# A change to a kernel

A Trainium2 kernel in raw Bass. Each change is traced through the code before it is run; then its result is given, and at the end why.

## The inputs

From the reference program:

~~~python
kernel_name = 'mk_gnn_resnorm_d4_gnn_r8_2c1adf'
~~~

The reference program's inputs, by name, type and shape:

~~~text
x: float32 [6250, 128]
src: int32 [106250]
dst: int32 [106250]
edge_attr_128: float32 [106250, 128]
edge_type_4: int32 [106250]
edge_weight: float32 [106250]
L0_gnn_u: float32 [64, 128]
L0_gnn_W1a: float32 [256, 256]
L0_gnn_b1a: float32 [256]
L0_gnn_W1b: float32 [256, 128]
L0_gnn_b1b: float32 [128]
L0_gnn_W2a: float32 [384, 256]
L0_gnn_b2a: float32 [256]
L0_gnn_W2b: float32 [256, 128]
L0_gnn_b2b: float32 [128]
L1_gnn_W: float32 [128, 128]
L1_gnn_b: float32 [128]
L1_gnn_Wr: float32 [128, 128]
L1_gnn_br: float32 [128]
L1_gnn_gamma: float32 [128]
L1_gnn_beta: float32 [128]
L2_gnn_W: float32 [128, 128]
L2_gnn_b: float32 [128]
L3_gnn_W1: float32 [4, 128, 128]
L3_gnn_root1: float32 [128, 128]
L3_gnn_b1: float32 [128]
L3_gnn_W2: float32 [4, 128, 128]
L3_gnn_root2: float32 [128, 128]
L3_gnn_b2: float32 [128]
~~~

## The kernel

This version passes the check below. Parts that the changes do not touch are left out, as marked.

~~~python
from contextlib import ExitStack
import numpy as np
import concourse.bass as bass
from concourse import mybir
P = 128
N = 6250
E = 106250
F = 128
HID = 256
RELS = 4
U = 4
SLOTS = 4
GE = U * P
ITERS = -(-E // (GE * SLOTS))
GROUPS = ITERS * SLOTS
TILES = GROUPS * U
# ... lines 17 to 22 stand in the diff
NP = CHUNKS * CH
NT = NP // P
SUB = CH // 2
ACC = NP + WIN
PRIME_SLOT = SLOTS
PRIME_BANK = 2
PRIME_PAIR = 4
EPS = 1e-5
F32 = mybir.dt.float32
BF16 = mybir.dt.bfloat16
I32 = mybir.dt.int32
U32 = mybir.dt.uint32
ALU = mybir.AluOpType
ACT = mybir.ActivationFunctionType
AX_X = mybir.AxisListType.X
def gnn(nc, x_rows, x_cols, src, dst, first, etype, eweight, ea_cols, u0, W1a, b1a, W1b, b1b, W2a, b2a, W2b, b2b,
        gW, gb, gWr, gbr, gamma, beta, mW, mb, rW1, rroot1, rb1, rW2, rroot2, rb2, out):
    with ExitStack() as ctx:
        def sb(name, shape, dt=F32):
            return ctx.enter_context(nc.sbuf_tensor(name, shape, dt))
        def sem(name):
            return ctx.enter_context(nc.semaphore(name))
        def sems(name, n):
            return [sem(f"{name}{i}") for i in range(n)]
        tables = [nc.dram_tensor("table_pre", [NP, HID], F32).ap(),
                  nc.dram_tensor("table_gcn", [NP, F], F32).ap(),
                  nc.dram_tensor("table_mean", [NP, F], F32).ap(),
                  nc.dram_tensor("table_rel1", [NP * RELS, F], F32).ap(),
                  nc.dram_tensor("table_rel2", [NP * RELS, F], F32).ap()]
        acc = sb("acc", [P, 3, ACC])
        rest = acc[:, 1, 0:NP]
        X = sb("X", [P, NT, F])
        srci = sb("srci", [P, TILES + SLOTS * U], I32)
        reli = sb("reli", [P, TILES + SLOTS * U], I32)
        dstf = sb("dstf", [P, TILES])
        local = sb("local", [P, TILES])
        src_lo = sb("src_lo", [P, TILES])
        src_hi = sb("src_hi", [P, TILES])
# ... lines 61 to 67 stand in the diff
        iota_b = sb("iota_b", [P, P], BF16)
        ones_b = sb("ones_b", [P, P], BF16)
        zeros_b = sb("zeros_b", [P, P], BF16)
        w1a = sb("w1a", [P, 2, HID])
        w1b = sb("w1b", [P, 2, F])
        w2a = sb("w2a", [P, 3, HID])
        w2b = sb("w2b", [P, 2, F])
        w_gcn = sb("w_gcn", [P, F])
        w_res = sb("w_res", [P, F])
        w_mean = sb("w_mean", [P, F])
        w_rel = [sb("w_rel1", [P, RELS, F]), sb("w_rel2", [P, RELS, F])]
        w_root = [sb("w_root1", [P, F]), sb("w_root2", [P, F])]
        bias = sb("bias", [P, 16])
        B1B, B2A0, B2A1, GB, GBR, GAMMA, BETA, MB, RB1, RB2, U0 = range(11)
        b1a_row = sb("b1a_row", [P, HID])
        b2b_row = sb("b2b_row", [P, F])
        c2 = sb("c2", [P, 2])
        stat = sb("stat", [P, 32])
        MINL, MAXL, SLOW, FAST, STEP, WOFF, EPSC, NMEAN, SSQ, VAR, RSTD, SCALE, SHIFT, WMIN, WMAX, WNEG, RNDS, STDB, WMAXP, WNEGP = range(20)
        roundsi = sb("roundsi", [1, 1], I32)
        dsc = sb("dsc", [P, NT])
        dtmp = sb("dtmp", [P, NT])
        bn = sb("bn", [P, 2, CT, 6])
# ... lines 91 to 95 left out
        def view(at, *shape):
            size = int(np.prod(shape))
            names = "abc"[:len(shape)]
            return work[:, at:at + size].rearrange(
                f"p ({' '.join(names)}) -> p {' '.join(names)}", **dict(zip(names, shape)))
        gat = view(0, SLOTS, U, HID)
        hid = view(4096, SLOTS, U * HID)
        ea = view(8192, SLOTS, GE)
# ... lines 104 to 112 left out
        pre_rows = view(4096, 2, CT, HID)
# ... lines 114 to 119 left out
        staging_a = work[:, 0:TILES].bitcast(I32)
        staging_b = work[:, 1024:1024 + TILES].bitcast(I32)
        staging_c = work[:, 2048:2048 + GROUPS].bitcast(I32)
        staging_d = work[:, 3072:3072 + TILES].bitcast(I32)
        staging_e = work[:, 10240:10240 + TILES]
        bank = [ctx.enter_context(nc.psum_tensor(f"bank{i}", [P, 512], F32)) for i in range(8)]
        HIST = 6
        s_idx, s_param, s_weight = sem("s_idx"), sem("s_param"), sem("s_weight")
        s_const, s_ident, s_prep, s_vote, s_all = sem("s_const"), sem("s_ident"), sem("s_prep"), sem("s_vote"), sem("s_all")
# ... lines 129 to 131 left out
        gathered = [sems(f"gathered{p}_", SLOTS) for p in range(5)]
        hot_ready, seg_done, accumulated = sems("hot_ready", 5), sems("seg_done", 5), sems("accumulated", 5)
# ... lines 134 to 137 left out
        ea_ready = sems("ea_ready", SLOTS)
        pre_done, pre_added, relu_done = sem("pre_done"), sem("pre_added"), sem("relu_done")
        block = ctx.enter_context(nc.Block())
        def chunks(eng, body):
            body(0, 0, False)
            body(1, 1, False)
            with eng.Fori(1, CHUNKS // 2 - 1) as it:
                body(it * 2, 0, False)
                body(it * 2 + 1, 1, False)
# ... lines 147 to 150 left out
        def cols(k, sub=None):
            return bass.ds(k * CH, CH) if sub is None else bass.ds(k * CH + sub * SUB, SUB)
        def node_rows(table, k):
            return table.rearrange("(t p) c -> p t c", p=P)[:, bass.ds(k * CT, CT), :]
# ... lines 155 to 165 left out
        def start_act_loads(act):
            act.dma_start(staging_a, dst).then_inc(s_idx, 16)
            act.dma_start(staging_c, first.partition_broadcast(P)).then_inc(s_idx, 16)
# ... lines 169 to 174 left out
            act.dma_start(bias[:, B2A1:B2A1 + 1], b2a[F:HID].rearrange("(f o) -> f o", o=1)).then_inc(s_param, 16)
# ... lines 176 to 188 left out
        def start_pe(pe):
            pe.wait_ge(s_weight, 32)
            def body(k, s, last):
                pe.wait_ge(xT0_ready[s], (k - s) * 8 + 16)
                if later(k, 1):
                    pe.wait_ge(y_added, k * 3)
                for t in range(CT):
                    mm = pe.matmul(bank[t // 2][:, t % 2 * HID:(t % 2 + 1) * HID], xT0[:, s, t * P:(t + 1) * P],
                                   w1a[:, 0, :], start=True, stop=True)
                mm.then_inc(y_done, 1)
            chunks(pe, body)
        def start_dve_rows(dve):
            dve.wait_ge(s_weight, 32)
            def body(k, s, last):
                for b in range(3):
                    n = 2 if b < 2 else 1
                    dve.wait_ge(y_done, k + 1)
                    if later(k, 2):
                        dve.wait_ge(table_stored[0][s], (k - s) * 8)
                    dve.tensor_tensor(pre_rows[:, s, 2 * b:2 * b + n, :],
                                      bank[b][:, 0:n * HID].rearrange("p (t h) -> p t h", t=n),
                                      b1a_row[:, :].unsqueeze(1).broadcast_to([P, n, HID]), ALU.add).then_inc(y_added, 1)
            chunks(dve, body)
        def start_act_store(act):
            def body(k, s, last):
                act.wait_ge(y_added, k * 3 + 3)
                act.dma_start(node_rows(tables[0], k), pre_rows[:, s, :, :]).then_inc(table_stored[0][s], 16)
            chunks(act, body)
        def start_pool(pool):
            pool.iota(staging_d[:, 0:P], pattern=[[1, P]], base=0, channel_multiplier=0).then_inc(s_const, 1)
            pool.memset(ident[:, :], 0.0).then_inc(s_const, 1)
            pool.memset(ones_b[:, :], 1.0).then_inc(s_const, 1)
            pool.memset(zeros_b[:, :], 0.0).then_inc(s_const, 1)
            pool.memset(acc[:, :, :], 0.0).then_inc(s_const, 1)
            pool.memset(stat[:, EPSC:EPSC + 1], EPS).then_inc(s_const, 1)
            pool.wait_ge(s_const, 2)
            pool.affine_select(out=ident[:, :], in_=ident[:, :], compare_op=ALU.not_equal, fill=1.0, base=0,
                               pattern=[[-1, P]], channel_multiplier=1).then_inc(s_ident, 1)
            pool.wait_ge(s_vote, 3)
            RMAX = bass.bass_isa.ReduceOp.max
            pool.partition_all_reduce(stat[:, SLOW:SLOW + 1], stat[:, MAXL:MAXL + 1], P, RMAX).then_inc(s_all, 1)
            pool.partition_all_reduce(stat[:, WMAX:WMAX + 1], stat[:, WMAXP:WMAXP + 1], P, RMAX).then_inc(s_all, 1)
            pool.partition_all_reduce(stat[:, WNEG:WNEG + 1], stat[:, WNEGP:WNEGP + 1], P, RMAX).then_inc(s_all, 1)
        def start_dve(dve):
            n = [0]
            def done(ins):
                n[0] += 1
                ins.then_inc(s_prep, 1)
                dve.wait_ge(s_prep, n[0])
            dve.wait_ge(s_const, 6)
            done(dve.tensor_copy(iota[:, :], staging_d[:, 0:P]))
            done(dve.tensor_copy(iota_b[:, :], staging_d[:, 0:P]))
            dve.wait_ge(s_idx, 80)
            done(dve.tensor_copy(dstf[:, :], staging_a))
            done(dve.tensor_copy(firstf[:, :], staging_c))
            done(dve.tensor_tensor(local[:, :].rearrange("p (g u) -> p g u", u=U),
                                   dstf[:, :].rearrange("p (g u) -> p g u", u=U),
                                   firstf[:, :].unsqueeze(2).broadcast_to([P, GROUPS, U]), ALU.subtract))
            done(dve.tensor_reduce(stat[:, MINL:MINL + 1], local[:, :], AX_X, ALU.min))
            done(dve.tensor_reduce(stat[:, MAXL:MAXL + 1], local[:, :], AX_X, ALU.max))
            done(dve.tensor_scalar(stat[:, MINL:MINL + 1], stat[:, MINL:MINL + 1], -1.0, None, ALU.mult))
            done(dve.tensor_scalar(stat[:, MAXL:MAXL + 1], stat[:, MAXL:MAXL + 1], 1.0 - WIN, stat[:, MINL:MINL + 1],
                                   ALU.add, ALU.max))
            done(dve.tensor_reduce(stat[:, WMAXP:WMAXP + 1], staging_e, AX_X, ALU.max))
            done(dve.tensor_reduce(stat[:, WMIN:WMIN + 1], staging_e, AX_X, ALU.min))
            done(dve.tensor_scalar(stat[:, WNEGP:WNEGP + 1], stat[:, WMIN:WMIN + 1], -1.0, None, ALU.mult))
            dve.sem_inc(s_vote, 3)
            done(dve.tensor_scalar(reli[:, 0:TILES], srci[:, 0:TILES], 7, None, ALU.logical_shift_right))
            done(dve.tensor_copy(src_hi[:, :], reli[:, 0:TILES]))
            done(dve.tensor_scalar(staging_d, srci[:, 0:TILES], P - 1, None, ALU.bitwise_and))
            done(dve.tensor_copy(src_lo[:, :], staging_d))
            done(dve.scalar_tensor_tensor(reli[:, 0:TILES], srci[:, 0:TILES], float(RELS), staging_b, ALU.mult, ALU.add))
            done(dve.tensor_copy(reli[:, TILES:], reli[:, 0:SLOTS * U]))
            dve.wait_ge(s_all, 3)
            done(dve.tensor_scalar(stat[:, SLOW:SLOW + 1], stat[:, SLOW:SLOW + 1], 0.0, None, ALU.is_gt))
# ... lines 264 to 271 left out
        def load_rounds(eng):
            eng.wait_ge(s_rounds, 1)
            return eng.value_load(roundsi[0:1, 0:1], min_val=1, max_val=WINDOWS)
        def groups(eng, rounds, body, each_round=None):
            with eng.Fori(0, rounds) as r:
                if each_round:
                    each_round(r)
                with eng.Fori(0, ITERS) as it:
                    m = r * ITERS + it
                    body(it, m, m * SLOTS)
        def idx_of(p):
            return reli if p >= 3 else srci
        def pass_act_first(act, p, rounds):
            if p:
                act.wait_ge(idx_ready[p - 1], rounds * GROUPS + SLOTS)
# ... lines 287 to 292 left out
        def next_idx(act, p, it, m, q):
            act.wait_ge(gathered[p][q], (m + 1) * 16 * U)
            act.sem_inc(gate, 1)
            act.copy(slot_idx[:, q, :], idx_of(p)[:, bass.ds((it * SLOTS + SLOTS + q) * U, U)]).then_inc(idx_ready[p], 1)
        def pass_pool(pool, p, rounds):
            width = HID if p == 0 else F
            for s in table_stored[p]:
                pool.wait_ge(s, STORED)
                pool.sem_inc(gate, 1)
            def body(it, m, n):
                for q in range(SLOTS):
                    pool.wait_ge(idx_ready[p], n + q + 1)
                    pool.sem_inc(gate, 1)
                    if p == 0:
                        pool.wait_ge(relu_done, (n + q) * 2 + 2)
                    else:
                        pool.wait_ge(seg_done[p], n + q + 1)
                    pool.sem_inc(gate, 1)
                    for u in range(U):
                        pool.indirect_dma_start(
                            gat[:, q, u, 0:width], None, tables[p],
                            bass.IndirectOffsetOnAxis(ap=slot_idx[:, q, u:u + 1].bitcast(U32), axis=0),
                        ).then_inc(gathered[p][q], 16)
            groups(pool, rounds, body)
        def round_setup(dve, p, r):
            s = setup_step[p]
            dve.wait_ge(s, r * 4 + 1)
            dve.tensor_scalar(base[:, :], firstf[:, :], stat[:, FAST:FAST + 1], stat[:, WOFF:WOFF + 1],
                              ALU.mult, ALU.add).then_inc(s, 1)
            dve.wait_ge(s, r * 4 + 2)
# ... lines 323 to 334 stand in the diff
            ins = dve.tensor_tensor(hot[:, q, :].rearrange("p (u w) -> p u w", u=U),
                                    iota[:, 0:WIN].unsqueeze(1).broadcast_to([P, U, WIN]),
                                    mine.unsqueeze(2).broadcast_to([P, U, WIN]), ALU.is_equal)
            if p == 0:
                dve.tensor_tensor(hot_hi[:, q, :, :], iota[:, 0:NT].unsqueeze(1).broadcast_to([P, U, NT]),
                                  src_hi[:, bass.ds((it * SLOTS + q) * U, U)].unsqueeze(2).broadcast_to([P, U, NT]),
                                  ALU.is_equal)
                for u in range(U):
                    ins = dve.tensor_scalar(hot_lo[:, q, u, :], iota_b[:, :],
                                            src_lo[:, bass.ds((it * SLOTS + q) * U + u, 1)], None, ALU.is_equal)
            ins.then_inc(hot_ready[p], 1)
        def weighted_hot(dve, p, it, n, q):
            dve.wait_ge(seg_done[p], n + q + 1)
            for u in range(U):
                t = (it * SLOTS + q) * U + u
                ins = dve.tensor_scalar(hot[:, q, u * WIN:(u + 1) * WIN], iota[:, 0:WIN], local[:, bass.ds(t, 1)],
                                        ew[:, bass.ds(t, 1)], ALU.is_equal, ALU.mult)
            ins.then_inc(hot_ready[p], 1)
# ... lines 353 to 360 stand in the diff
            dve.sem_inc(accumulated[p], PRIME_BANK)
            dve.memset(stat[:, WOFF:WOFF + 1], 0.0).then_inc(setup_step[p], 1)
            if p == 0:
# ... lines 364 to 396 stand in the diff
            dve.wait_ge(accumulated[p], rounds * GROUPS + PRIME_BANK)
            dve.sem_inc(pass_done[p], 1)
        def segment_sum(pe, p, n, q):
            pe.wait_ge(hot_ready[p], n + q + 1)
            pe.wait_ge(accumulated[p], n + q + 1)
            into = bank[4 + q % 2]
            if p:
                for u in range(U):
                    mm = pe.matmul(into[:, 0:WIN], gat[:, q, u, 0:F], hot[:, q, u * WIN:(u + 1) * WIN],
                                   start=(u == 0), stop=(u == U - 1))
            else:
                for c in range(2):
                    for u in range(U):
                        pe.matmul(into[:, c * WIN:(c + 1) * WIN], hid[:, q, u * HID + c * F:u * HID + (c + 1) * F],
                                  hot[:, q, u * WIN:(u + 1) * WIN], start=(u == 0), stop=(u == U - 1))
                upper = hot[:, q, :].bitcast(BF16).rearrange("p (u w t) -> p u w t", u=U, t=2)
                for u in range(U):
                    pe.matmul(into[:, 2 * WIN:3 * WIN], ones_b[:, :], upper[:, u, :, 1], start=(u == 0), stop=(u == U - 1))
                for u in range(U):
                    mm = pe.matmul(bank[HIST][:, 0:NT], hot_lo[:, q, u, :], hot_hi[:, q, u, :], start=False, stop=False,
                                   skip_group_check=True)
            mm.then_inc(seg_done[p], 1)
        def pass_pe(pe, p, rounds):
            pe.sem_inc(seg_done[p], PRIME_SLOT)
            if p == 0:
                pe.sem_inc(pre_done, 2 * SLOTS)
# ... lines 423 to 450 stand in the diff
            act.preload_act_table(ACT.Relu)
            def body(it, m, n):
                for q in range(SLOTS):
                    for h in range(2):
                        act.wait_ge(pre_added, (n + q) * 2 + h + 1 + PRIME_PAIR)
                        act.wait_ge(seg_done[0], n + q + 1)
                        act.activation(hid[:, q, h * 2 * HID:(h + 1) * 2 * HID],
                                       gat[:, q, 2 * h:2 * h + 2, :].rearrange("p u c -> p (u c)"),
                                       ACT.Relu).then_inc(relu_done, 1)
                    next_idx(act, 0, it, m, q)
            groups(act, rounds, body)
        def pass_act(act, p, rounds):
            def body(it, m, n):
                for q in range(SLOTS):
                    next_idx(act, p, it, m, q)
            groups(act, rounds, body)
        def pass0_sp(sp, rounds):
            def body(it, m, n):
                for q in range(SLOTS):
                    sp.wait_ge(pre_done, (n + q) * 2 + 2)
                    sp.sem_inc(gate, 1)
                    sp.dma_start(ea[:, q, :], ea_cols[:, bass.ds((it * SLOTS + q) * GE, GE)]).then_inc(ea_ready[q], 16)
            groups(sp, rounds, body)
        def norm_stats(dve, step, k, s):
            for j in range(CT):
                ins = dve.bn_stats(bn[:, s, j, :], tsum[:, s, j, :])
            ins.then_inc(step, 1)
            dve.wait_ge(step, k * 4 + 1)
# ... lines 479 to 481 left out
            ins.then_inc(step, 1)
        def norm_root(act, step, root, k, s):
            act.wait_ge(step, k * 4 + 2)
            act.activation(std[:, s * CT:(s + 1) * CT], mv[:, s * CT:(s + 1) * CT, 1], ACT.Sqrt,
                           bias=stat[:, EPSC:EPSC + 1]).then_inc(root, 1)
        def norm_apply(dve, step, root, k, s, to):
            dve.wait_ge(root, k + 1)
            dve.reciprocal(rstd[:, s * CT:(s + 1) * CT], std[:, s * CT:(s + 1) * CT]).then_inc(step, 1)
            dve.wait_ge(step, k * 4 + 3)
# ... lines 491 to 493 left out
            ins.then_inc(step, 1)
        def x_row(k):
            return lambda j: X[:, bass.ds(k * CT + j, 1), :].rearrange("p o f -> p (o f)")
        def two_banks(a, b):
            return ((0, 3, bank[a][:, 0:3 * F]), (3, 2, bank[b][:, 0:2 * F]))
        def turn(pe, tile_of, a, b):
            for t0, n, into in two_banks(a, b):
                for j in range(n):
                    mm = pe.transpose(into[:, j * P:(j + 1) * P], tile_of(t0 + j), ident[:, :])
            return mm
        def xT_tile(s):
            return lambda t: xT[:, s, t * P:(t + 1) * P]
        def add_x(dve, k, s, a, b, done):
            for t0, n, b_ in two_banks(a, b):
                dve.tensor_tensor(tsum[:, s, t0:t0 + n, :], b_.rearrange("p (t f) -> p t f", f=F),
                                  X[:, bass.ds(k * CT + t0, n), :], ALU.add).then_inc(done, 1)
# ... lines 510 to 513 left out
        (n0_mean, n0_agg, n0_aggT, n0_hid, n0_relu, n0_out, n0_step, n0_root, n0_pre, n0_bias, n0_rows, n0_c2, n0_deg,
         n0_sum) = (sem(f"n0_{x}") for x in ("mean", "agg", "aggT", "hid", "relu", "out", "step", "root", "pre", "bias", "rows",
# ... lines 516 to 533 left out
        def node0_pe(pe):
# ... lines 535 to 537 left out
            for c in range(2):
                mm = pe.matmul(bank[7][:, c:c + 1], w2a[:, 2, c * F:(c + 1) * F], bias[:, U0:U0 + 1], start=True, stop=True)
            mm.then_inc(n0_c2, 1)
            def agg(k, s):
# ... lines 542 to 544 left out
                for sub in range(2):
                    for c in range(2):
                        mm = pe.matmul(bank[sub][:, 0:SUB], w1b[:, c, :],
                                       mean[:, s, c * CH + sub * SUB:c * CH + (sub + 1) * SUB], start=(c == 0), stop=(c == 1))
                mm.then_inc(n0_agg, 1)
            def body(k, s, last):
# ... lines 551 to 553 left out
                for c in range(2):
                    for sub in range(2):
                        pe.matmul(bank[2 + 2 * c + sub][:, 0:SUB], w2a[:, 0, c * F:(c + 1) * F],
                                  xT[:, s, sub * SUB:(sub + 1) * SUB], start=True, stop=False)
                pe.wait_ge(n0_aggT, k * 2 + 2)
                for c in range(2):
                    for sub in range(2):
                        mm = pe.matmul(bank[2 + 2 * c + sub][:, 0:SUB], w2a[:, 1, c * F:(c + 1) * F],
                                       aggT[:, s, sub * SUB:(sub + 1) * SUB], start=False, stop=True)
                mm.then_inc(n0_hid, 1)
# ... lines 564 to 570 left out
                for t0, n, into in two_banks(6, 7):
                    for j in range(n):
                        for c in range(2):
                            at = c * CH + (t0 + j) * P
                            mm = pe.matmul(into[:, j * F:(j + 1) * F], h2T[:, s, at:at + P], w2b[:, c, :],
                                           start=(c == 0), stop=(c == 1))
                mm.then_inc(n0_out, 1)
            agg(0, 0)
            chunks(pe, body)
        def node0_act(act):
# ... lines 581 to 584 left out
            def body(k, s, last):
                act.wait_ge(n0_hid, k + 1)
                for c in range(2):
                    for sub in range(2):
                        act.activation(h2T[:, s, c * CH + sub * SUB:c * CH + (sub + 1) * SUB],
                                       bank[2 + 2 * c + sub][:, 0:SUB], ACT.Relu, bias=c2[:, c:c + 1]).then_inc(n0_relu, 1)
                norm_root(act, n0_step, n0_root, k, s)
                act.wait_ge(n0_step, k * 4 + 4)
                if later(k, 2):
                    act.wait_ge(table_stored[1][s], (k - s) * 8)
                act.sem_inc(gate, 1)
                for j in range(CT):
                    ins = act.activation(rows[:, s, j, :], x_row(k)(j), ACT.Copy, scale=dsc[:, bass.ds(k * CT + j, 1)])
                ins.then_inc(n0_rows, 1)
            chunks(act, body)
        def node0_dve(dve):
            dve.wait_ge(s_param, PARAMS)
            dve.wait_ge(n0_c2, 1)
            dve.tensor_tensor(c2[:, :], bank[7][:, 0:2], bias[:, B2A0:B2A1 + 1], ALU.add)
            dve.tensor_scalar(dsc[:, :], bank[HIST][:, 0:NT], 1.0, None, ALU.max).then_inc(n0_deg, 1)
# ... lines 605 to 620 left out
            def body(k, s, last):
                dve.wait_ge(n0_agg, k + 1)
                if later(k, 2):
                    dve.wait_ge(n0_hid, k - 1)
                for sub in range(2):
                    half = slice(sub * SUB, (sub + 1) * SUB)
                    dve.scalar_tensor_tensor(aggT[:, s, half], ratio[:, s, half], bias[:, B1B:B1B + 1], bank[sub][:, 0:SUB],
                                             ALU.mult, ALU.add).then_inc(n0_aggT, 1)
                if not last:
                    means(k + 1, 1 - s)
                dve.wait_ge(n0_out, k + 1)
                add_x(dve, k, s, 6, 7, n0_sum)
                dve.wait_ge(n0_sum, k * 2 + 2)
                dve.tensor_tensor(tsum[:, s, :, :], tsum[:, s, :, :], b2b_row[:, :].unsqueeze(1).broadcast_to([P, CT, F]),
                                  ALU.add).then_inc(n0_bias, 1)
                dve.wait_ge(n0_bias, k + 1)
                norm_stats(dve, n0_step, k, s)
                norm_apply(dve, n0_step, n0_root, k, s, x_row(k))
            means(0, 0)
            chunks(dve, body)
        r1_row, r1_turn, r1_xT, r1_mm, r1_relu = (sem(f"r1_{x}") for x in ("row", "turn", "xT", "mm", "relu"))
        def side1_pe(pe):
            def body(k, s, last):
                pe.wait_ge(r1_row, k + 1)
                if later(k, 1):
                    pe.wait_ge(r1_xT, k * 2)
                turn(pe, lambda t: rows[:, s, t, :], 0, 1).then_inc(r1_turn, 1)
                pe.wait_ge(r1_xT, k * 2 + 2)
                if later(k, 1):
                    pe.wait_ge(r1_relu, k * 2)
                for sub in range(2):
                    mm = pe.matmul(bank[2 + sub][:, 0:SUB], w_res[:, :], xT[:, s, sub * SUB:(sub + 1) * SUB], start=True, stop=True)
                mm.then_inc(r1_mm, 1)
            chunks(pe, body)
        def side1_act(act):
# ... lines 656 to 659 left out
            def body(k, s, last):
                if later(k, 2):
                    act.wait_ge(r1_turn, k - 1)
                    act.sem_inc(gate, 1)
                act.activation(rows[:, s, :, :], X[:, bass.ds(k * CT, CT), :], ACT.Copy).then_inc(r1_row, 1)
                act.wait_ge(r1_turn, k + 1)
                if later(k, 2):
                    act.wait_ge(r1_mm, k - 1)
                for t0, n, b in two_banks(0, 1):
                    act.activation(xT[:, s, t0 * P:(t0 + n) * P], b, ACT.Copy).then_inc(r1_xT, 1)
                act.wait_ge(r1_mm, k + 1)
                act.sem_inc(gate, 1)
                for sub in range(2):
                    act.activation(rest[:, cols(k, sub)], bank[2 + sub][:, 0:SUB], ACT.Relu,
                                   bias=bias[:, GBR:GBR + 1]).then_inc(r1_relu, 1)
            chunks(act, body)
        (n1_rs, n1_mean, n1_mm, n1_relu, n1_y, n1_bn, n1_c, n1_u, n1_turn, n1_sum, n1_step, n1_root, n1_one) = (
            sem(f"n1_{x}") for x in ("rs", "mean", "mm", "relu", "y", "bn", "c", "u", "turn", "sum", "step", "root", "one"))
        def node1_pool(pool):
            clear_sums(pool, 1, n1_mean)
        def node1_act(act):
            act.wait_ge(pass_done[1], 1)
            act.preload_act_table(ACT.Sqrt)
            def body(k, s, last):
                if later(k, 2):
                    act.wait_ge(n1_mean, k - 1)
                    act.sem_inc(gate, 1)
                act.activation(rdeg[:, s, :], acc[:, 2, cols(k)], ACT.Sqrt).then_inc(n1_rs, 1)
                if later(k, 1):
                    after(k - 1, 1 - s)
                if last:
                    after(k, s)
            def after(k, s):
# ... lines 693 to 695 left out
                for sub in range(2):
                    ins = act.activation(aggT[:, s, sub * SUB:(sub + 1) * SUB], bank[2 * s + sub][:, 0:SUB], ACT.Relu,
# ... lines 698 to 708 left out
        def node1_pe(pe):
            pe.wait_ge(pass_done[1], 1)
            def body(k, s, last):
                pe.wait_ge(n1_mean, k + 1)
                if later(k, 2):
                    pe.wait_ge(n1_relu, k - 1)
                for sub in range(2):
                    mm = pe.matmul(bank[2 * s + sub][:, 0:SUB], w_gcn[:, :], mean[:, s, sub * SUB:(sub + 1) * SUB],
                                   start=True, stop=True)
                mm.then_inc(n1_mm, 1)
# ... lines 719 to 731 left out
            def body(k, s, last):
                if not last:
                    scaled(k + 1, 1 - s)
                dve.wait_ge(n1_relu, k + 1)
                dve.tensor_tensor(rest[:, cols(k)], rest[:, cols(k)], aggT[:, s, :], ALU.add).then_inc(n1_y, 1)
# ... lines 737 to 768 left out
        def node1_sp(sp):
            def store(k, s, last):
                sp.wait_ge(n1_step, k * 4 + 4)
                sp.sem_inc(gate, 1)
                sp.dma_start(node_rows(tables[2], k), X[:, bass.ds(k * CT, CT), :]).then_inc(table_stored[2][s], 16)
            chunks(sp, store)
        BY_ACT, BY_DVE = (0, 2), (1, 3, 4)
        class Rel:
            def __init__(self, name):
                self.xT, self.root_mm, self.root, self.mm, self.by_act, self.by_dve = (
                    sem(f"{name}_{x}") for x in ("xT", "root_mm", "root", "mm", "by_act", "by_dve"))
        rel1, rel2 = Rel("rel1"), Rel("rel2")
        def rel_pe(pe, i, rel, k, s, parts):
            pe.wait_ge(rel.xT, k * parts + parts)
            for sub in range(2):
                mm = pe.matmul(bank[sub][:, 0:SUB], w_root[i][:, :], xT[:, s, sub * SUB:(sub + 1) * SUB], start=True, stop=True)
            mm.then_inc(rel.root_mm, 1)
            for t in range(CT):
# ... lines 787 to 791 left out
                pe.matmul(bank[3 + t][:, :], xT[:, s, t * P:(t + 1) * P], w_rel[i][:, :, :].rearrange("p r f -> p (r f)"),
                          start=True, stop=True).then_inc(rel.mm, 1)
        def rel_act(act, p, i, rel, k, s):
            act.wait_ge(rel.root_mm, k + 1)
            act.sem_inc(gate, 1)
            for sub in range(2):
                act.activation(rest[:, cols(k, sub)], bank[sub][:, 0:SUB], ACT.Identity,
# ... lines 799 to 801 left out
            for t in BY_ACT:
                act.wait_ge(rel.mm, k * CT + t + 1)
                act.activation(rel_rows[:, s, t, :], bank[3 + t][:, :], ACT.Copy).then_inc(rel.by_act, 1)
        def rel_dve(dve, p, rel, k, s):
# ... lines 806 to 808 left out
            for t in BY_DVE:
                dve.wait_ge(rel.mm, k * CT + t + 1)
                dve.tensor_copy(rel_rows[:, s, t, :], bank[3 + t][:, :]).then_inc(rel.by_dve, 1)
# ... lines 812 to 820 left out
        (n2_mean, n2_mm, n2_min, n2_relu, n2_exp, n2_u, n2_turn, n2_sum, n2_bn, n2_mv, n2_std, n2_row, n2_turn2, n2_kept) = (
            sem(f"n2_{x}") for x in ("mean", "mm", "min", "relu", "exp", "u", "turn", "sum", "bn", "mv", "std", "row", "turn2",
                                     "kept"))
        def node2_pe(pe):
            pe.wait_ge(pass_done[2], 1)
            def product(k, s):
# ... lines 827 to 830 left out
                for sub in range(2):
                    mm = pe.matmul(bank[2 * s + sub][:, 0:SUB], w_mean[:, :], mean[:, s, sub * SUB:(sub + 1) * SUB],
                                   start=True, stop=True)
                mm.then_inc(n2_mm, 1)
            def body(k, s, last):
                if not last:
                    product(k + 1, 1 - s)
                pe.wait_ge(n2_u, k + 1)
                if later(k, 2):
                    pe.wait_ge(n2_sum, k * 2 - 2)
                turn(pe, xT_tile(s), 4 + 2 * s, 5 + 2 * s).then_inc(n2_turn, 1)
# ... lines 842 to 852 left out
        def node2_act(act):
            act.wait_ge(pass_done[2], 1)
            act.preload_act_table(ACT.Exp)
            def body(k, s, last):
                act.wait_ge(n2_min, k * 2 + 2)
                if later(k, 2):
                    act.wait_ge(n2_u, k - 1)
                for sub in range(2):
                    ins = act.activation(aggT[:, s, sub * SUB:(sub + 1) * SUB], bank[2 * s + sub][:, 0:SUB], ACT.Relu,
                                         bias=bias[:, MB:MB + 1])
                ins.then_inc(n2_relu, 1)
                act.activation(h2T[:, s, CH:2 * CH], h2T[:, s, 0:CH], ACT.Exp).then_inc(n2_exp, 1)
# ... lines 865 to 867 left out
            def relations(k, s, last):
                act.wait_ge(n2_turn2, k + 1)
                if later(k, 2):
                    act.wait_ge(rel1.mm, (k - 1) * CT)
# ... lines 872 to 875 left out
        def node2_dve(dve):
# ... lines 877 to 880 left out
            def tail(k, s):
                dve.wait_ge(n2_turn, k + 1)
                for t0, n, b in two_banks(4 + 2 * s, 5 + 2 * s):
                    x_ = X[:, bass.ds(k * CT + t0, n), :]
# ... lines 885 to 896 left out
                dve.tensor_scalar(mv[:, bass.ds(k * CT, CT), :], mv_slot[:, s, :, :], 1.0, None, ALU.mult).then_inc(n2_mv, 1)
            def body(k, s, last):
                dve.wait_ge(n2_mm, k + 1)
                if later(k, 2):
                    dve.wait_ge(n2_exp, k - 1)
                for sub in range(2):
                    dve.tensor_scalar(h2T[:, s, sub * SUB:(sub + 1) * SUB], bank[2 * s + sub][:, 0:SUB], bias[:, MB:MB + 1], 0.0,
                                      ALU.add, ALU.min).then_inc(n2_min, 1)
                if not last:
                    means(k + 1, 1 - s)
                dve.wait_ge(n2_exp, k + 1)
                if later(k, 2):
                    dve.wait_ge(n2_turn, k - 1)
                dve.scalar_tensor_tensor(xT[:, s, :], h2T[:, s, CH:2 * CH], -1.0, aggT[:, s, :], ALU.add,
                                         ALU.add).then_inc(n2_u, 1)
                if later(k, 1):
                    tail(k - 1, 1 - s)
                if last:
                    tail(k, s)
# ... lines 916 to 920 left out
            def applied(k, s):
# ... lines 922 to 925 left out
                for j in range(CT):
                    t = bass.ds(k * CT + j, 1)
# ... lines 928 to 936 left out
        def node2_pool(pool):
            clear_sums(pool, 2, n2_mean)
            def keep(k, s, last):
                pool.wait_ge(n2_row, k + 1)
                pool.sem_inc(gate, 1)
                pool.tensor_copy(X[:, bass.ds(k * CT, CT), :], rows[:, s, :, :]).then_inc(n2_kept, 1)
# ... lines 943 to 949 left out
            def body(k, s, last):
                if not last:
                    summed(k + 1, 1 - s)
                rel_dve(dve, 4, rel2, k, s)
            summed(0, 0)
            chunks(dve, body)
        def node3_act(act):
            act.wait_ge(pass_done[3], 1)
            def body(k, s, last):
                act.wait_ge(n3_sum, k + 1)
                if later(k, 2):
                    act.wait_ge(rel2.mm, (k - 1) * CT)
                act.activation(xT[:, s, :], h2T[:, s, 0:CH], ACT.Relu).then_inc(rel2.xT, 1)
                rel_act(act, 4, 1, rel2, k, s)
# ... lines 964 to 966 left out
            def body(k, s, last):
                if later(k, 1):
                    pe.wait_ge(rel2.root, k * 2)
                rel_pe(pe, 1, rel2, k, s, 1)
# ... lines 971 to 973 left out
        n4_u, n4_turn, n4_sum, n4_step, n4_root = (sem(f"n4_{x}") for x in ("u", "turn", "sum", "step", "root"))
# ... lines 975 to 980 left out
            def body(k, s, last):
                if not last:
                    summed(k + 1, 1 - s)
                dve.wait_ge(n4_turn, k + 1)
                add_x(dve, k, s, 2 * s, 2 * s + 1, n4_sum)
                dve.wait_ge(n4_sum, k * 2 + 2)
                norm_stats(dve, n4_step, k, s)
                if later(k, 2):
                    dve.wait_ge(out_stored[s], (k - s) * 8)
                    dve.sem_inc(gate, 1)
                norm_apply(dve, n4_step, n4_root, k, s, lambda j: rows[:, s, j, :])
# ... lines 992 to 994 left out
            def body(k, s, last):
                pe.wait_ge(n4_u, k + 1)
                if later(k, 2):
                    pe.wait_ge(n4_sum, k * 2 - 2)
                turn(pe, xT_tile(s), 2 * s, 2 * s + 1).then_inc(n4_turn, 1)
# ... lines 1000 to 1002 left out
            def body(k, s, last):
                norm_root(act, n4_step, n4_root, k, s)
# ... lines 1005 to 1086 left out
def kernel(x, src, dst, edge_attr_128, edge_type_4, edge_weight, **w):
# ... lines 1088 to 1091 left out
    x = np.pad(np.asarray(x), ((0, NP - N), (0, 0)))
# ... lines 1093 to 1095 left out
    arrays = {
# ... lines 1097 to 1100 left out
        "first": dst_pad[::GE],
# ... lines 1102 to 1116 left out
    out = nc.dram_tensor("out", (NP, F), F32, kind="ExternalOutput").ap()
# ... lines 1118 to 1120 left out
~~~

## The check

Each version is built for the chip and then run in the instruction-level simulator with its race detector on. The run must end, and the outputs must be finite and agree with the reference within bounds. A version can fail by a data race, a semaphore race, a deadlock, NaN or inf, wrong values, a read of memory that it has not written, or a refusal by the build. The simulator fills memory that was never written with NaN and refuses most reads of bytes that still belong to an earlier tile.

## Change 1, to the kernel above

~~~diff
--- before.py
+++ after.py
@@ -17,6 +17,7 @@
 EP = TILES * P
 WIN = 64
 WINDOWS = -(-N // WIN)
+LAG = 2
 CT = 5
 CH = CT * P
 CHUNKS = -(-N // (2 * CH)) * 2
@@ -61,7 +62,7 @@
         ew = sb("ew", [P, TILES])
         firstf = sb("firstf", [P, GROUPS])
         base = sb("base", [P, GROUPS])
-        basei = sb("basei", [1, GROUPS], I32)
+        basei = sb("basei", [1, GROUPS + SLOTS], I32)
         slot_idx = sb("slot_idx", [P, SLOTS, U], I32)
         ident = sb("ident", [P, P])
         iota = sb("iota", [P, P])
@@ -323,12 +324,13 @@
             dve.tensor_tensor(local[:, :].rearrange("p (g u) -> p g u", u=U),
                               dstf[:, :].rearrange("p (g u) -> p g u", u=U),
                               base[:, :].unsqueeze(2).broadcast_to([P, GROUPS, U]), ALU.subtract).then_inc(s, 1)
-            dve.tensor_copy(basei[:, :], base[0:1, :]).then_inc(s, 1)
+            dve.tensor_copy(basei[:, LAG:LAG + GROUPS], base[0:1, :]).then_inc(s, 1)
             dve.wait_ge(s, r * 4 + 4)
             dve.tensor_tensor(stat[:, WOFF:WOFF + 1], stat[:, WOFF:WOFF + 1], stat[:, STEP:STEP + 1],
                               ALU.add).then_inc(s, 1)
         def load_bases(dve, it):
-            return [dve.value_load(basei[0:1, bass.ds(it * SLOTS + q, 1)], min_val=0, max_val=NP) for q in range(SLOTS)]
+            return nc.values_load_multi_w_load_instructions(
+                basei[0:1, bass.ds(it * SLOTS, SLOTS)], engines=[mybir.EngineType.DVE], min_val=0, max_val=NP)[1]
         def one_hot(dve, p, it, n, q):
             dve.wait_ge(seg_done[p], n + q + 1)
             mine = local[:, bass.ds((it * SLOTS + q) * U, U)]
@@ -353,8 +355,8 @@
         def accumulate(dve, p, at, n, q):
             planes = 3 if p == 0 else 1
             there = acc[:, 0:planes, bass.ds(at, WIN)]
-            dve.wait_ge(seg_done[p], n + q + 1 + PRIME_SLOT)
-            dve.wait_ge(accumulated[p], n + q + PRIME_BANK)
+            dve.wait_ge(seg_done[p], n + (q + 1 + PRIME_SLOT))
+            dve.wait_ge(accumulated[p], n + (q + PRIME_BANK))
             dve.tensor_tensor(there, there, bank[4 + q % 2][:, 0:planes * WIN].rearrange("p (c w) -> p c w", c=planes),
                               ALU.add).then_inc(accumulated[p], 1)
         def pass_dve(dve, p, rounds):
@@ -364,33 +366,31 @@
                 dve.sem_inc(pre_added, PRIME_PAIR)
             else:
                 dve.wait_ge(acc_zero[p], 1)
-            def body(it, m, n):
+            step = weighted_hot if p >= 3 else one_hot
+            def body(r, it, first=False):
+                m = r * ITERS + it
+                n = m * SLOTS
                 at = load_bases(dve, it)
-                if p == 0:
-                    for q in range(SLOTS):
-                        one_hot(dve, p, it, n, q)
+                for q in range(SLOTS):
+                    step(dve, p, it, n, q)
+                    if not first or q >= LAG:
+                        accumulate(dve, p, at[q], n, q - LAG)
+                    if p == 0:
                         for h in range(2):
                             g = gat[:, q, 2 * h:2 * h + 2, :].rearrange("p u c -> p (u c)")
                             dve.wait_ge(gathered[p][q], (m + 1) * 16 * U)
                             dve.wait_ge(pre_done, (n + q) * 2 + h + 1 + 2 * SLOTS)
                             dve.tensor_tensor(g, g, bank[q % 2 * 2 + h][:, :], ALU.add).then_inc(pre_added, 1)
-                        if q:
-                            accumulate(dve, p, at[q - 1], n, q - 1)
-                    accumulate(dve, p, at[SLOTS - 1], n, SLOTS - 1)
-                else:
-                    for q in range(SLOTS):
-                        (weighted_hot if p >= 3 else one_hot)(dve, p, it, n, q)
-                    for q in range(SLOTS):
-                        accumulate(dve, p, at[q], n, q)
-            def setup(r):
+            with dve.Fori(0, rounds) as r:
                 round_setup(dve, p, r)
                 dve.wait_ge(setup_step[p], r * 4 + 5)
                 dve.sem_inc(gate, 1)
-            with dve.Fori(0, rounds) as r:
-                setup(r)
-                with dve.Fori(0, ITERS) as it:
-                    m = r * ITERS + it
-                    body(it, m, m * SLOTS)
+                body(r, 0, True)
+                with dve.Fori(1, ITERS) as it:
+                    body(r, it)
+                at = load_bases(dve, ITERS)
+                for q in range(LAG):
+                    accumulate(dve, p, at[q], (r + 1) * GROUPS, q - LAG)
                 if p == 0:
                     dve.wait_ge(hot_ready[0], (r + 1) * GROUPS)
                     dve.tensor_scalar(src_lo[:, :], src_lo[:, :], 0.0, -1.0, ALU.mult, ALU.add)
@@ -423,28 +423,36 @@
                 pe.wait_ge(s_const, 6)
                 pe.matmul(bank[HIST][:, 0:NT], zeros_b[:, :], zeros_b[:, 0:NT], start=True, stop=False, skip_group_check=True)
             def pre(m, n, q):
-                pe.wait_ge(ea_ready[q], (m + 1) * 16)
+                slot = q % SLOTS
+                pe.wait_ge(ea_ready[slot], (m + q // SLOTS + 1) * 16)
                 for h in range(2):
                     pe.wait_ge(pre_added, (n + q) * 2 + h + 1)
                     for j in range(2):
                         u = 2 * h + j
-                        mm = pe.matmul(bank[q % 2 * 2 + h][:, j * HID:(j + 1) * HID], ea[:, q, u * P:(u + 1) * P],
+                        mm = pe.matmul(bank[q % 2 * 2 + h][:, j * HID:(j + 1) * HID], ea[:, slot, u * P:(u + 1) * P],
                                        w1a[:, 1, :], start=True, stop=True)
                     mm.then_inc(pre_done, 1)
+            def body0(r, it, last=False):
+                m = r * ITERS + it
+                n = m * SLOTS
+                for q in range(SLOTS):
+                    pe.wait_ge(relu_done, (n + q) * 2 + 2 + 2 * SLOTS)
+                    segment_sum(pe, p, n, q)
+                    if not last or q + LAG < SLOTS:
+                        pre(m, n, q + LAG)
             def body(it, m, n):
-                if p == 0:
-                    for q in range(SLOTS):
-                        pre(m, n, q)
-                        if q:
-                            pe.wait_ge(relu_done, (n + q - 1) * 2 + 2 + 2 * SLOTS)
-                            segment_sum(pe, p, n, q - 1)
-                    pe.wait_ge(relu_done, (n + SLOTS - 1) * 2 + 2 + 2 * SLOTS)
-                    segment_sum(pe, p, n, SLOTS - 1)
-                else:
-                    for q in range(SLOTS):
-                        pe.wait_ge(gathered[p][q], (m + 1) * 16 * U)
-                        segment_sum(pe, p, n, q)
-            groups(pe, rounds, body)
+                for q in range(SLOTS):
+                    pe.wait_ge(gathered[p][q], (m + 1) * 16 * U)
+                    segment_sum(pe, p, n, q)
+            if p:
+                groups(pe, rounds, body)
+            else:
+                with pe.Fori(0, rounds) as r:
+                    for q in range(LAG):
+                        pre(r * ITERS, r * GROUPS, q)
+                    with pe.Fori(0, ITERS - 1) as it:
+                        body0(r, it)
+                    body0(r, ITERS - 1, True)
         def pass0_act(act, rounds):
             act.sem_inc(relu_done, 2 * SLOTS)
             pass_act_first(act, 0, rounds)
~~~

### Trace

1. The diff, hunk by hunk.
- `LAG = 2`, new constant.
- `basei` grows from 208 to 212 int32 columns (ITERS = ceil(106250/2048) = 52, GROUPS = 208).
- `round_setup` writes `basei[:, LAG:LAG + GROUPS]`, columns 2..209.
- `load_bases` becomes one multi-value load of `basei[0:1, ds(it*4, 4)]`, bounds 0..NP.
- `accumulate`: the waits are only re-parenthesised; q may now be negative.
- `pass_dve`: accumulate lags two groups, the first trip is peeled, a tail of two accumulates uses `load_bases(dve, ITERS)`. Touches `seg_done`, `accumulated`, `pre_added`, banks 0..5, `acc`.
- `pass_pe`: `pre` runs two groups ahead with `slot = q % SLOTS`; prologue of two `pre`, peeled last trip. Touches `ea`, `ea_ready`, `pre_done`, `relu_done`.

2. Who writes the `basei` columns that are loaded? The printed writer is `tensor_copy(basei[:, LAG:LAG + GROUPS], base[0:1, :])`, so column c holds the base of group c-2 for c in 2..209.
- Trip it=0: `ds(0, 4)` reads columns 0..3. Columns 0 and 1 lie below LAG and are not written by that copy.
- Trip it=25: columns 100..103, groups 98..101, all written.
- Trip it=51: columns 204..207, written.
- Tail, it=52: columns 208..211. Columns 208 and 209 hold groups 206 and 207; 210 and 211 lie past 209.
The diff adds no memset of `basei`, and the printed memsets in `start_pool` and `pass_dve` cover `ident`, `ones_b`, `zeros_b`, `acc` and two `stat` columns only. In the old version the copy covered `basei[:, :]` whole, so no other writer was needed, and none could have covered the four new columns under the old shape. The values `at[0]`, `at[1]` of trip 0 are skipped by `if not first or q >= LAG`, and `at[2]`, `at[3]` of the tail by `range(LAG)`. The load is still one access pattern of four elements, so it reads the unwritten bytes whether or not the registers are used. `basei` is its own `sb` tensor, not a view of `work`, so those bytes are fresh. The first such read comes in pass 0, round 0, `body(r, 0, True)`, on every schedule. The fill is an fp32 NaN pattern, which as int32 is also outside `min_val=0, max_val=NP`.

3. Are the used indices right? `accumulate(dve, p, at[q], n, q - LAG)` uses column it*4+q, group it*4+q-2, and waits for group n+q-2. They agree. The tail uses n = (r+1)*208 with q' = -2, -1: groups 206 and 207 of the round, columns 208 and 209. Bank `4 + q % 2` with q' = -2 gives 4 and q' = -1 gives 5 in Python, the same parity as the group. The indexing holds.

4. Accumulate waits. For group g = n+q': `seg_done >= g+1+4` means segment_sum g is complete, and `accumulated >= g+2` means accumulate g-1 is complete (primed by 2). The constants `q'+1+4` and `q'+2` are at least 3 and 0. Each round issues 2 + 51*4 + 2 = 208 accumulates, which matches `rounds * GROUPS + PRIME_BANK` at the end. `segment_sum` g waits `accumulated >= g+1`, i.e. accumulate g-2 done, which frees bank 4+g%2. Bank reuse is closed by that line.

5. DVE and PE for p = 0, cycle check. DVE order per group g: one_hot g, accumulate g-2, two adds for g. PE order: pre 0, pre 1, then per g: segment_sum g, pre g+2.
- one_hot g waits `seg_done >= g+1`, segment_sum g-4 done.
- accumulate g-2 needs segment_sum g-2, which needs hot g-2, relu g-2 (`relu_done >= 2g'+2+8`) and accumulate g-4, all earlier on DVE.
- add g waits `pre_done >= 2g+h+1+8`; pre g sits on PE right after segment_sum g-2 and waits `pre_added >= 2g+h+1`, primed by 4, so add (g-2, h) done.
For g=0: pre 0 needs `pre_added >= 1, 2`, met by the prime. For g=2: segment_sum 0, then pre 2 needs adds of group 0. For g=207: pre 207 is issued in the last trip at q=1 (q+LAG=3<4), and q=2, 3 issue none. Pre count per round: 2 + 51*4 + 2 = 208. Every wait points to an earlier group, so no cycle forms.

6. `ea` slots. pre for q+LAG = 4, 5 uses slot 0, 1 and waits `ea_ready[slot] >= (m+2)*16`, the load of the next trip. SP loads group g after `pre_done >= 2g+2`, primed by 8, so pre g-4 is done, the last reader of that slot. Pre g-4 precedes pre g on PE, so the load can proceed. One DMA is in flight per slot semaphore, as the Trainium skill's "DMA: Bandwidth & Descriptors" asks: one semaphore for each in-flight slot. Banks: `bank[q % 2 * 2 + h]` at q=4, 5 gives 0/1 and 2/3, matching the DVE reader's parity; the write waits for add g-2 on the same bank.

7. `gat` and gathers for p = 0. The gather for g waits `relu_done >= 2g+2`, relu g-4 done; that relu waited on `pre_added` for adds g-4. Add g waits `gathered[p][q] >= (m+1)*64`. ACT's relu g waits `seg_done >= g+1`, segment_sum g-4, before rewriting `hid`. The chain is unchanged in count and ordered.

8. Passes p >= 1. DVE: step g (needs segment_sum g-4), accumulate g-2 (needs segment_sum g-2). PE segment_sum g needs hot g and accumulate g-2, both issued in DVE slot g. `hot[:, q]` is rewritten only after `seg_done >= g+1`. No cycle and no open access.

9. Round boundary. `round_setup` of round r+1 rewrites `basei`, `base` and `local` after the tail. The tail loads are issued on DVE before it, and the load after the copy is behind `wait_ge(setup_step[p], r * 4 + 5)`, which counts the copy's increment. The `src_lo` rewrite stays behind `hot_ready[0] >= (r+1)*GROUPS`. These are ordered.

10. Build. `nc.values_load_multi_w_load_instructions(...)[1]` is new; the Trainium skill does not say what it returns or accepts. Peeling adds one more body and one more set of four registers per pass, while the multi-load replaces four single loads. Whether registers suffice cannot be told from the printed lines. The row of `basei` grows by 16 bytes.

11. Weighing. The semaphore counts, banks and slots close in steps 3 to 9. The one fault that follows from the printed lines is step 2: the first `load_bases` of pass 0 reads `basei` columns 0 and 1, which nothing has written, on every schedule and before any lagged accumulate; columns 210 and 211 repeat it at the tail. A build refusal of the new load would come earlier but has no support in the code. If the register load tolerates unwritten bytes and does not enforce its bounds, the unused values do no harm and the version would pass. The forecast is a stop at the read of never-written `basei` memory.

Verdict before the run: it reads memory that it has not written, or goes out of bounds (chance of passing: 33 in 100).

### Result

The version read memory that it had not written, or went out of bounds.

~~~text
RuntimeError: Attempt to read data for sbuf tensor basei (id: 17) accessed memory that's partially uninitialized
~~~

## Trying a fix

Step 2 found this fault: the message names `basei` and "partially uninitialized", which fits the four-column load over columns 0 and 1, and later 210 and 211. One zeroing of `basei` before any pass supplies the bytes, since the per-round copy never touches those columns.

~~~diff
--- before.py
+++ after.py
@@ -238,4 +238,5 @@
                 dve.wait_ge(s_prep, n[0])
             dve.wait_ge(s_const, 6)
+            dve.memset(basei[:, :], 0)
             done(dve.tensor_copy(iota[:, :], staging_d[:, 0:P]))
             done(dve.tensor_copy(iota_b[:, :], staging_d[:, 0:P]))
~~~

The whole of `basei` is zero before pass 0, and 0 lies within the load's bounds. The memset adds no increment, so `s_prep` counts stay; it relies on the next copy's `done` to cover it, as `one_hot` lets its last instruction signal for earlier ones. The copy in `round_setup` follows many such waits. The remaining risk is a race or a wrong value in the lagged pipeline that the early stop hid; steps 3 to 9 speak against one. Chance of passing: 75 in 100.

The patched version passed the check.

The run confirms that no read of unwritten `basei` bytes remains and that the lagged passes meet the check; the patched version was not run on a chip. The patch cures the fault: it adds no wait and gives up no part of the change. That `start_dve` runs before the passes rests on left-out lines, which the try did not say. A memset in `pass_dve`, ahead of the one on `stat`, could be another place; it was not run.

## Why change 1 failed

The rule comes from the message: every byte of a register load must have been written, whether or not its value is used. Before the change the copy in `round_setup` covered `basei[:, :]` whole, so no load could meet an unwritten column.

By the code the values of the four spare columns feed no accumulate, since `if not first or q >= LAG` and `range(LAG)` skip them, so the memset gives the load written bytes but changes no value that is used. What a load outside its declared bounds would do on the chip is open and was not run.

The trace in hindsight. Step 2 decided it. Step 5 ends rightly but is worded falsely in two places. The relu it lists as "earlier on DVE" runs on ACT. Not every wait points to an earlier group either: segment_sum g waits for hot g and relu g, and add g for pre g; no cycle forms because none of these needs its waiter.

Step 10 counts one added set of four registers and leaves out the tail's `load_bases(dve, ITERS)`, which is a second. Its doubts are settled: the multi-load and the peeled bodies build.

Step 2's remark that the fill is "outside `min_val=0, max_val=NP`" played no part, since the read itself was refused. Its claim of no other writer rested partly on left-out lines, and the message bears it out for part of the refused read. Its inference that no earlier writer could have covered the unwritten columns does not hold: columns 0 and 1 exist under the old shape too, and a write to `basei[:, :]` would have grown with the tensor. Step 11's doubt about unwritten bytes is settled too: the simulator refuses a register load of them. The patched version keeps the waits of steps 3 to 9 unchanged.

To carry over. When a change shifts a write or widens a read, as the lag and the batched register load do here, compare the written range with every read, above all on the first and the tail trip. In most reads, this register load among them, elements whose values are discarded are still read and need a writer ordered before the read.
